# Zero-filling the DRAM scratch that carries the sheared key-bias windows, with the zero-fill semaphore total adjusted

A Trainium2 kernel in raw Bass, reviewed for correctness before it was run.

## The reference

~~~python
import numpy as np
import jax
import jax.numpy as jnp
def _softmax(x, axis=-1):
    return jax.nn.softmax(x, axis=axis)
def _gelu(x):
    return jax.nn.gelu(x, approximate=True)
def _silu(x):
    return jax.nn.silu(x)
def _sigmoid(x):
    return jax.nn.sigmoid(x)
def _layernorm(x, axis=-1, eps=1e-05):
    m = jnp.mean(x, axis=axis, keepdims=True)
    v = jnp.var(x, axis=axis, keepdims=True)
    return (x - m) / jnp.sqrt(v + eps)
def _scatter_add(tgt, idx, src, axis=0):
    return tgt.at[idx].add(src)
def _segment_sum(src, seg, n):
    return jax.ops.segment_sum(src, seg, n)
kernel_name = 'mk_prb_d1_jaxref_r8_d39e0a'
def setup_inputs(seed: int=0):
    np.random.seed(seed)
    _w = jnp.asarray
    def _L0_attn_setup():
        import jax, jax.numpy as jnp
        import numpy as np
        NUM_BUCKETS = 63
        def _rp_bucket(N):
            rel = jnp.arange(N)[None, :] - jnp.arange(N)[:, None]
            half = NUM_BUCKETS // 2
            return (jnp.clip(rel, -half, half) + half).astype(jnp.int32)
        key = jax.random.key(seed)
        ks = jax.random.split(key, 7)
        B, N, C, H = (4, 128, 128, 16)
        hd = C // H
        g = lambda k, shp, sc: jax.random.normal(k, shp, jnp.float32) * sc
        return {'x': g(ks[0], (B, N, C), 1.0), 'w_qkv': g(ks[1], (3 * C, C), C ** (-0.5)), 'w_proj': g(ks[2], (C, C), C ** (-0.5)), 'b_proj': jnp.zeros((C,), jnp.float32), 'rpe_q_table': g(ks[3], (H, hd, NUM_BUCKETS), 0.02), 'rpe_k_table': g(ks[4], (H, hd, NUM_BUCKETS), 0.02), 'rpe_v_table': g(ks[5], (H, NUM_BUCKETS, hd), 0.02)}
    _L0_attn_in = _L0_attn_setup()
    def _L0_ffn_setup():
        import jax, jax.numpy as jnp
        import numpy as np
        E = 64
        K = 6
        CAP = 64
        ROUTE_SCALE = 1.0
        key = jax.random.key(seed)
        ks = jax.random.split(key, 9)
        B, S, D, I = (2, 128, 128, 88)
        SI = 2 * I
        s = 0.02
        return {'x': jax.random.normal(ks[0], (B, S, D), jnp.float32), 'gate_w': jax.random.normal(ks[1], (E, D), jnp.float32) * s, 'gate_b': jnp.zeros((E,), jnp.float32), 'w1': jax.random.normal(ks[2], (E, I, D), jnp.float32) * s, 'w2': jax.random.normal(ks[3], (E, D, I), jnp.float32) * s, 'w3': jax.random.normal(ks[4], (E, I, D), jnp.float32) * s, 'ws1': jax.random.normal(ks[5], (SI, D), jnp.float32) * s, 'ws2': jax.random.normal(ks[6], (D, SI), jnp.float32) * s, 'ws3': jax.random.normal(ks[7], (SI, D), jnp.float32) * s}
    _L0_ffn_in = _L0_ffn_setup()
    _d = {'L0_attn_x': _L0_attn_in['x'], 'L0_attn_w_qkv': _L0_attn_in['w_qkv'], 'L0_attn_w_proj': _L0_attn_in['w_proj'], 'L0_attn_b_proj': _L0_attn_in['b_proj'], 'L0_attn_rpe_q_table': _L0_attn_in['rpe_q_table'], 'L0_attn_rpe_k_table': _L0_attn_in['rpe_k_table'], 'L0_attn_rpe_v_table': _L0_attn_in['rpe_v_table'], 'L0_ffn_gate_w': _L0_ffn_in['gate_w'], 'L0_ffn_gate_b': _L0_ffn_in['gate_b'], 'L0_ffn_w1': _L0_ffn_in['w1'], 'L0_ffn_w2': _L0_ffn_in['w2'], 'L0_ffn_w3': _L0_ffn_in['w3'], 'L0_ffn_ws1': _L0_ffn_in['ws1'], 'L0_ffn_ws2': _L0_ffn_in['ws2'], 'L0_ffn_ws3': _L0_ffn_in['ws3']}
    _x0 = _d['L0_attn_x']
    _d['L0_attn_x'] = jax.random.normal(jax.random.fold_in(jax.random.key(seed), 1), (4, 1024, 128), dtype=_x0.dtype)
    del _x0
    return _d
def reference(L0_attn_x, L0_attn_w_qkv, L0_attn_w_proj, L0_attn_b_proj, L0_attn_rpe_q_table, L0_attn_rpe_k_table, L0_attn_rpe_v_table, L0_ffn_gate_w, L0_ffn_gate_b, L0_ffn_w1, L0_ffn_w2, L0_ffn_w3, L0_ffn_ws1, L0_ffn_ws2, L0_ffn_ws3):
    def _L0_attn_ref(x, w_qkv, w_proj, b_proj, rpe_q_table, rpe_k_table, rpe_v_table):
        import jax, jax.numpy as jnp
        import numpy as np
        NUM_BUCKETS = 63
        def _rp_bucket(N):
            rel = jnp.arange(N)[None, :] - jnp.arange(N)[:, None]
            half = NUM_BUCKETS // 2
            return (jnp.clip(rel, -half, half) + half).astype(jnp.int32)
        B, N, C = x.shape
        H = rpe_k_table.shape[0]
        hd = C // H
        scale = hd ** (-0.5)
        qkv = (x @ w_qkv.T).reshape(B, N, 3, H, hd).transpose(2, 0, 3, 1, 4)
        q, k, v = (qkv[0] * scale, qkv[1], qkv[2])
        attn = jnp.einsum('bhid,bhjd->bhij', q, k)
        rp = _rp_bucket(N)
        idx = rp[None, None]
        qL = jnp.einsum('bhid,hdm->bhim', q, rpe_k_table)
        attn = attn + jnp.take_along_axis(qL, idx, axis=-1)
        kL = jnp.einsum('bhjd,hdm->bhjm', k * scale, rpe_q_table)
        attn = attn + jnp.swapaxes(jnp.take_along_axis(kL, idx, axis=-1), 2, 3)
        attn = jax.nn.softmax(attn, axis=-1)
        out = jnp.einsum('bhij,bhjd->bhid', attn, v)
        a_t = attn.transpose(2, 3, 0, 1)
        S = jax.vmap(lambda a, seg: jax.ops.segment_sum(a, seg, num_segments=NUM_BUCKETS))(a_t, rp)
        out = out + jnp.einsum('inbh,hnd->bhid', S, rpe_v_table)
        x_out = out.transpose(0, 2, 1, 3).reshape(B, N, C)
        return x_out @ w_proj.T + b_proj
    def _L0_ffn_ref(x, gate_w, gate_b, w1, w2, w3, ws1, ws2, ws3):
        import jax, jax.numpy as jnp
        import numpy as np
        E = 64
        K = 6
        CAP = 64
        ROUTE_SCALE = 1.0
        shape = x.shape
        D = shape[-1]
        xf = x.reshape(-1, D)
        T = xf.shape[0]
        scores = jax.nn.softmax(xf @ gate_w.T, axis=-1)
        _, idx = jax.lax.top_k(scores + gate_b, K)
        weights = jnp.take_along_axis(scores, idx, axis=1) * ROUTE_SCALE
        flat_e = idx.reshape(-1)
        order = jnp.argsort(flat_e)
        se = flat_e[order]
        counts = jnp.bincount(flat_e, length=E)
        starts = jnp.cumsum(counts) - counts
        pos = jnp.arange(T * K) - starts[se]
        tok = order // K
        xb = jnp.zeros((E, CAP, D), xf.dtype).at[se, pos].set(xf[tok], mode='drop')
        h = jax.nn.silu(jnp.einsum('ecd,eid->eci', xb, w1)) * jnp.einsum('ecd,eid->eci', xb, w3)
        yb = jnp.einsum('eci,edi->ecd', h, w2)
        valid = (pos < CAP).astype(xf.dtype)
        contrib = yb[se, jnp.minimum(pos, CAP - 1)]
        wf = weights.reshape(-1)[order] * valid
        y = jnp.zeros_like(xf).at[tok].add(contrib * wf[:, None])
        z = jax.nn.silu(xf @ ws1.T) * (xf @ ws3.T) @ ws2.T
        return (y + z).reshape(shape)
    x = L0_attn_x
    xn = _layernorm(x, axis=-1)
    x = x + _L0_attn_ref(xn, L0_attn_w_qkv, L0_attn_w_proj, L0_attn_b_proj, L0_attn_rpe_q_table, L0_attn_rpe_k_table, L0_attn_rpe_v_table) + _L0_ffn_ref(xn, L0_ffn_gate_w, L0_ffn_gate_b, L0_ffn_w1, L0_ffn_w2, L0_ffn_w3, L0_ffn_ws1, L0_ffn_ws2, L0_ffn_ws3)
    return x
_drawn_inputs = setup_inputs
def setup_inputs(seed=0):
    import zlib
    import numpy as np
    out = dict(_drawn_inputs(seed))
    spreads = {'L0_attn_b_proj': (0.0, 0.367), 'L0_ffn_gate_b': (0.0, 0.8)}
    factors = {'L0_attn_rpe_q_table': 39.96,
     'L0_attn_rpe_k_table': 64.0,
     'L0_attn_rpe_v_table': 16.493,
     'L0_ffn_gate_w': 8.0,
     'L0_ffn_w1': 8.0,
     'L0_ffn_w2': 8.0,
     'L0_ffn_w3': 8.0,
     'L0_ffn_ws1': 8.0,
     'L0_ffn_ws2': 8.0,
     'L0_ffn_ws3': 8.0}
    for name, (base, spread) in spreads.items():
        noise = np.random.default_rng([zlib.crc32(name.encode()), seed]).standard_normal(out[name].shape)
        drawn = base * np.exp(spread * noise) if base else spread * noise
        out[name] = jnp.asarray(drawn.astype(out[name].dtype))
    for name, factor in factors.items():
        out[name] = (out[name] * factor).astype(out[name].dtype)
    return out
~~~

## The kernel before

This version produced NaN or inf:

~~~text
NonfiniteError: aj_d has 5952 nan elements, 6.0546875%
~~~

Parts that the change does not touch are left out, as marked.

~~~python
from contextlib import ExitStack
import concourse.bass as bass
from concourse import mybir
F32 = mybir.dt.float32
BF16 = mybir.dt.bfloat16
I32 = mybir.dt.int32
ALU = mybir.AluOpType
ACT = mybir.ActivationFunctionType
AX = mybir.AxisListType
P = 128
COMBOS = 6
K_PART = [0, 0, 1, 1, 0, 2]
Q_PART = [0, 1, 0, 1, 2, 0]
TILE = 32
WIN = 3 * TILE
SPAN = 6 * TILE
REACH = SPAN + P - 1
VARS = 2
DIST = 4 * TILE - 1
ROW_M = 8
ROW_S = 11
ROW_L = 65
ROW_K = 73
ROWS = 71
IMAGE = ROWS - ROW_S
LOW = DIST - 1
DROW = 1024 + 128
SLOTS = 16
LAG = 6
PAIR = 2
CHUNKS = 4
PITCH = 1024 + TILE
BIG = 1.0e30
# ... lines 34 to 36 left out
def span(lo, hi, half):
    lo, hi = max(lo, 512 * half), min(hi, 512 * half + 512)
    return (lo, hi) if lo < hi else None
def value_variant(r):
# ... lines 41 to 48 left out
def program(nc, x, wqkvg, w_proj, b_proj, rk_far, rq_far, rk_dist, rq_dist, rv_rows, rv_far,
            gate_b, w13, w2, ws1, ws3, ws2, ident_c, tri_c, kconst_c, vmask_c, slot_c, out):
    B, N, C = x.shape
    T = B * N
    NB = T // P
    G = T // 512
    H = 16
    HD = C // H
    HEADS = B * H
    NJ = N // P
    E = gate_b.shape[1]
    I = w13.shape[3]
    QUADS = E // 4
    assert (T // 512) % 2 == 0 and QUADS % 2 == 0
    SC = float(HD) ** -0.5
    CAP = 64
    hm = 30
    LISTS = 25
    ctx = ExitStack()
    with ctx:
        def sb(name, shape, dt=F32):
            return ctx.enter_context(nc.sbuf_tensor(name, shape, dt))
        def sem(name):
            return ctx.enter_context(nc.semaphore(name))
        def dram(name, shape, dt=F32):
            return nc.dram_tensor(name, shape, dt, kind="Internal").ap()
# ... lines 75 to 78 left out
        toe_d = dram("toe_d", [H, REACH, HD])
        aj_d = dram("aj_d", [3, 4 * WIN * PITCH], BF16)
        xn_d = dram("xn_d", [T, C + E])
        acc_d = dram("acc_d", [T + P, C])
        yb_d = dram("yb_d", [E * CAP, C])
        X = sb("X", [P, NB, C])
        XNA = sb("XNA", [P, NB, C])
        VR = sb("VR", [P, B, NJ, H, HD])
        TV = sb("TV", [P, H, VARS, HD])
        PT = sb("PT", [P, TILE + NJ * N + TILE])
# ... lines 89 to 98 left out
        WT = sb("WT", [P, PAIR, 2 * N])
# ... lines 100 to 102 left out
        ajp = sb("ajp", [P, 3, NJ, P], BF16)
        eye3 = sb("eye3", [P, TILE], BF16)
        WP = sb("WP", [P, NJ, SPAN])
        TOE = sb("TOE", [P, SPAN, HD])
        Ym = sb("Ym", [P, 512])
        ysel = sb("ysel", [P, 2, HD])
        ymask = sb("ymask", [P, 8])
        Oev = sb("Oev", [P, 2, 256])
        mx = sb("mx", [TILE, 3, TILE])
        mparts = sb("mparts", [TILE, 3, TILE], BF16)
        rden = sb("rden", [P, 4, 2])
        ident = sb("ident", [P, P])
        zcol = sb("zcol", [P, 1])
        identb = sb("identb", [P, P], BF16)
        wp = sb("wp", [P, C])
        yg = sb("yg", [P, 6 * C])
        tiles = E // 2
        tok_i = sb("tok_i", [P, 3, tiles], I32)
        tok_f = sb("tok_f", [P, 4, tiles])
        tcol = sb("tcol", [P, NB])
        KT = sb("KT", [P, CAP + T // 8])
        lists = sb("lists", [P, CAP])
        slots = sb("slots", [E, CAP])
        ew = sb("ew", [P, 4 * 2 * I])
        ew2 = sb("ew2", [P, 4 * C])
        exb = sb("exb", [P, 2, C + E])
        LGt = sb("LG", [P, NB * E])
        LG = LGt[:, :].rearrange("p (a e) -> p a e", e=E)
        def cut(t, at, shape, dt=F32):
            n = 1
            for s in shape[1:]:
                n *= s
            w = n if dt == F32 else n // 2
            a = t[:, at:at + w]
            if dt != F32:
                a = a.bitcast(dt)
            names = " ".join("abcd"[:len(shape) - 1])
            kw = {"abcd"[k]: shape[k + 1] for k in range(len(shape) - 1)}
            return (a.rearrange(f"p ({names}) -> p {names}", **kw) if len(shape) > 2 else a), at + w
        at = 0
        QB = NB // 4
        RB, at = cut(ew2, 0, [P, QB, E])
        RV66, at = cut(ew, 0, [P, QB, E + 2])
        WPf = WP[:, :, :].rearrange("p a b -> p (a b)")
        TOEf = TOE[:, :, :].rearrange("p a b -> p (a b)")
        CF, fz = cut(PT, 0, [P, 512])
        QR, fz = cut(PT, fz, [P, 512])
        KR, CR = WPf[:, 0:512], WPf[:, 512:N]
        QP0, fz = cut(PT, fz, [P, 3, 512], BF16)
        QP = [QP0]
        KP = [cut(TOEf, 0, [P, 3, 512], BF16)[0]]
        CP = [cut(TOEf, 768, [P, 3, 512], BF16)[0]]
        QP1, fz = cut(PT, fz, [P, 3, 512], BF16)
        KP1, fz = cut(PT, fz, [P, 3, 512], BF16)
        CP1, fz = cut(PT, fz, [P, 3, 512], BF16)
        QP.append(QP1)
        KP.append(KP1)
        CP.append(CP1)
        KF, fz = cut(PT, fz, [P, 512])
        EX, fz = cut(PT, fz, [P, 2, 512])
        Z, fz = cut(PT, fz, [P, 1024])
        XT, fz = cut(PT, fz, [P, 2, 512])
        QF, fz = cut(PT, fz, [P, 512])
        assert fz <= TILE + NJ * N
        WTf = WT[:, :, :].rearrange("p a b -> p (a b)")
        CT = WTf[:, 2 * N:3 * N].rearrange("p (a n) -> p a n", a=2)
        WTb = WTf.bitcast(BF16).rearrange("p (r s j n) -> p r s j n", r=PAIR, s=4, j=NJ)
        at = 0
        HG, at = cut(WTf, at, [P, 2, 512])
        wq_s, at = cut(WTf, at, [P, 3 * C + E])
        ws1_s, at = cut(WTf, at, [P, 2 * I])
        ws3_s, at = cut(WTf, at, [P, 2 * I])
        ws2_s, at = cut(WTf, at, [P, 2, C])
        bp_s, at = cut(WTf, at, [P, C])
        cqk, at = cut(WTf, at, [P, 2, 2 * H])
        st6, at = cut(WTf, at, [P, NB, 6])
        mean, at = cut(WTf, at, [P, NB])
        rstd, at = cut(WTf, at, [P, NB])
        tmpn, at = cut(WTf, at, [P, 2, NB])
        assert at <= 3072
        ygf = yg[:, :]
        at = 0
        gb_s, at = cut(ygf, at, [P, E])
        trib, at = cut(ygf, at, [P, P], BF16)
        rmax, at = cut(ygf, at, [P, NB])
        rsum, at = cut(ygf, at, [P, NB])
        top8, at = cut(ygf, at, [P, NB, 8])
        pcol, at = cut(ygf, at, [P, 1])
        assert at <= 6 * C
        rvr_s = WPf[0:DIST, N:N + C]
        rev_s = WPf[:, N + C:N + 2 * C]
        vm_s = WPf[0:2, N + 2 * C:N + 2 * C + 2 * P]
        rvf_s = ew[0:2, 0:C]
        tres = exb[:, :, 0:P]
        tprt, _ = cut(ew2[:, :], 0, [P, 3, 2, P], BF16)
        XNAf = XNA[:, :, :].rearrange("p a b -> p (a b)")
        LGf = LGt[:, :]
        W13, W2, XB = [], [], []
        for t13, t2, tx in ((ew, ew2, exb[:, :, :].rearrange("p a c -> p (a c)")),
                            (XNAf[:, 0:2048], XNAf[:, 704:2048], XNAf[:, 1216:2048]),
                            (XNAf[:, 2048:4096], XNAf[:, 2752:4096], XNAf[:, 3264:4096]),
                            (LGf, LGf[:, 704:2048], LGf[:, 1216:2048]),
                            (ygf, WPf[:, 0:4 * C], WPf[:, 4 * C:7 * C])):
            W13.append(t13[:, 0:8 * I].rearrange("p (m w i) -> p m w i", w=2, i=I))
            W2.append(t2[:, 0:4 * C].rearrange("p (m c) -> p m c", c=C))
            XB.append(tx[:, 0:2 * (C + E)].rearrange("p (a c) -> p a c", c=C + E))
        SETS = len(W13)
        assert 8 * I == 704
        XBT = [TOEf[:, 256 * p:256 * p + 256] for p in range(2)]
        EH = [TOEf[0:I, 512 + 256 * p:768 + 256 * p] for p in range(2)]
        EG = [dq_e[0:I, 256 * p:256 * p + 256] for p in range(2)]
        EY = [dq_s[:, 512 * p:512 * p + 256].rearrange("p (a n) -> p a n", n=P) for p in range(2)]
        Y = XNA
        PS = ctx.enter_context(nc.psum_tensor("PS", [P, 8, 512], F32))
        MISC = PS[:, 6:8, :].rearrange("p a b -> p (a b)")
        w_in, x_in, c_in, tabs_in = sem("w_in"), sem("x_in"), sem("c_in"), sem("tabs_in")
        zero_set, zeros_out, ones_out, acc_zeroed, zcol_set = (
            sem("zero_set"), sem("zeros_out"), sem("ones_out"), sem("acc_zeroed"), sem("zcol_set"))
        psum_zeroed, pads_set = sem("psum_zeroed"), sem("pads_set")
        dve_step, cut_step = sem("dve_step"), sem("cut_step")
        bn_done, max_step, rden_ready = sem("bn_done"), sem("max_step"), sem("rden_ready")
        stats_ready, rstd_ready = sem("stats_ready"), sem("rstd_ready")
        xn_ready, c_half = sem("xn_ready"), sem("c_half")
        xt_psum, xt_ready, qk_psum, qf_ready, kf_ready = (
            sem("xt_psum"), sem("xt_ready"), sem("qk_psum"), sem("qf_ready"), sem("kf_ready"))
        vg_psum, vg_copied = sem("vg_psum"), sem("vg_copied")
        sh_psum, sh_silu, sh_ready, z_psum, z_added = (
            sem("sh_psum"), sem("sh_silu"), sem("sh_ready"), sem("z_psum"), sem("z_added"))
        c_psum, cf_ready, cqk_scaled = sem("c_psum"), sem("cf_ready"), sem("cqk_scaled")
        q_cut, k_cut, c_cut, stacks_out = sem("q_cut"), sem("k_cut"), sem("c_cut"), [sem("stacks_out0"), sem("stacks_out1")]
        tv_psum, tv_ready, tabs_cut, tabs_out = (
            sem("tv_psum"), sem("tv_ready"), sem("tabs_cut"), sem("tabs_out"))
        route_max, route_exp, scores_ready, key_ready, key_psum, key_read, lists_ready, lists_psum, tok_read, tok_ready, pt_free = (
            sem("route_max"), sem("route_exp"), sem("scores_ready"), sem("key_ready"), sem("key_psum"), sem("key_read"),
            sem("lists_ready"), sem("lists_psum"), sem("tok_read"), sem("tok_ready"), sem("pt_free"))
        exb_zeroed = sem("exb_zeroed")
        list_of, halves_ready, halves_in = sem("list_of"), sem("halves_ready"), sem("halves_in")
        rows_out, y_in, acc_added, acc_in = sem("rows_out"), [sem(f"y_in{n}") for n in range(4)], sem("acc_added"), sem("acc_in")
        rows1_in, rows2_in, qd_in, ka_in = sem("rows1_in"), sem("rows2_in"), sem("qd_in"), sem("ka_in")
        wt_in = [sem(f"wt_in{q}") for q in range(CHUNKS)]
        s1_ready, s1_read, s2_ready, s2_read = (
            sem("s1_ready"), sem("s1_read"), sem("s2_ready"), sem("s2_read"))
        top_ready, top_psum, top_read, mparts_ready, mrow_in = (
            sem("top_ready"), sem("top_psum"), sem("top_read"), sem("mparts_ready"), sem("mrow_in"))
        dq_psum, dq_copied, dq_out, dq_in = sem("dq_psum"), sem("dq_copied"), sem("dq_out"), sem("dq_in")
        aj_psum, aj_high, aj_copied, aj_mid, aj_parts, aj_out = (
            sem("aj_psum"), sem("aj_high"), sem("aj_copied"), sem("aj_mid"), sem("aj_parts"), sem("aj_out"))
        win_in, toe_in, toe_out = [sem("win_in0"), sem("win_in1")], sem("toe_in"), sem("toe_out")
        y_psum, ym_ready = sem("y_psum"), sem("ym_ready")
        v_ready, pv_done, o_copied, fin_psum, on_ready = (
            sem("v_ready"), sem("pv_done"), sem("o_copied"), sem("fin_psum"), sem("on_ready"))
        ex_T, ex_Tc, ex_h, ex_silu, ex_g, ex_y, ex_yc, ex_out = (
            sem("ex_T"), sem("ex_Tc"), sem("ex_h"),
            sem("ex_silu"), sem("ex_g"), sem("ex_y"), sem("ex_yc"), [sem("ex_out0"), sem("ex_out1")])
        w13_in = [sem(f"w13_in{k}") for k in range(SETS)]
        w2_in = [sem(f"w2_in{k}") for k in range(SETS)]
        xb_in = [sem(f"xb_in{k}") for k in range(SETS)]
        rel_done = sem("rel_done")
        y_added = sem("y_added")
        pj_T, pj_Tc, pj_y, pj_add, stored = (
            sem("pj_T"), sem("pj_Tc"), sem("pj_y"), sem("pj_add"), sem("stored"))
        def live(h, c):
            return c is None or 0 <= h < HEADS
        def iterations(eng, body):
            for h in range(-4, hm):
                body(0, h, True)
            yield
            for h in range(hm, HEADS + 2):
                body(0, h, True)
        def routing(h):
            q, j = divmod(h + 3, 7)
            return (q, j) if 0 <= q < 4 else (None, None)
        def fresh(h):
            return h % 2 == 0 or h == hm - 1
        def after(g, count, n=1):
            return not isinstance(g, int) or g + n < count
        def projected(h, s):
            early = G // 2
            return {(HEADS, 10): range(0, early // 2), (HEADS + 1, 0): range(early // 2, early),
                    (None, None): range(early, G)}.get((h, s), ())
        def load_w13(eng, e):
            k = e % SETS
            eng.dma_start(W13[k].rearrange("p (j a) w i -> p j (a w i)", j=2),
                          w13.rearrange("p (j m) w i -> p j m (w i)", j=2)[:, :, 2 * e:2 * e + 2, :].rearrange("p j a n -> p j (a n)")
                          ).then_inc(w13_in[k], 16)
        def load_w2(eng, e):
            k = e % SETS
            eng.dma_start(W2[k][0:I, :, :].rearrange("p (j a) c -> p j (a c)", j=2),
                          w2.rearrange("i (j m) c -> i j m c", j=2)[:, :, 2 * e:2 * e + 2, :].rearrange("i j a c -> i j (a c)")
                          ).then_inc(w2_in[k], 16)
        def place(h):
            pair, r = divmod(h, 2 * H)
            return 2 * pair + r % 2, r // 2
        def rows(t, offset, pattern):
            return bass.AP(t.tensor, offset, pattern)
        ROWS_IN = 16 * 2
        TABLES = 16 * 3
        WINDOWS = 16
        AJ_OUT = 16 * 3
        STORES = 16 * (2 * COMBOS + 4)
        ZEROS = 16 * 4
        ACC_ZEROS = 16 * ((T + P) // (2 * (C + E)))
        ROWS_OUT = 16 * (G + 4)
        block = ctx.enter_context(nc.Block())
        @block.sync
        def _(sp):
            def parts_out(dst, src, part, sem_):
                for n in range(0, COMBOS, 2):
                    a, b = part[n], part[n + 1]
                    s = src[:, a:a + 1, :].ap
                    view = bass.AP(src.tensor, src[:, a:a + 1, :].offset,
                                   [list(s[0]), [(b - a) * src.ap[1][0], 2], list(s[-1])])
                    sp.dma_start(dst[:, n:n + 2, :], view).then_inc(sem_, 16)
            def rows_out_of(img, tok, src, part, sem_):
                for n in range(COMBOS):
                    sp.dma_start(img[:, 0:COMBOS * HD, tok].rearrange("h (d n) t -> h d n t", n=COMBOS)[:, :, n, :],
                                 src[:, part[n], :]).then_inc(sem_, 16)
            xv = x.rearrange("b (j p) c -> p (b j) c", p=P)
            for g in range(4):
                n = NB // 4
                sp.dma_start(X[:, n * g:n * g + n, :], xv[:, n * g:n * g + n, :]).then_inc(x_in, 16)
            for dst, src in ((tres[:, 0, :], rk_dist), (tres[:, 1, :], rq_dist), (ident[:, :], ident_c)):
                sp.dma_start(dst, src).then_inc(tabs_in, 16)
            for dst, src in ((wq_s, wqkvg), (ws1_s, ws1), (ws3_s, ws3), (wp[:, :], w_proj),
                             (cqk[:, 0, :], rk_far), (cqk[:, 1, :], rq_far)):
                sp.dma_start(dst, src).then_inc(w_in, 16)
            sp.dma_start(ws2_s[0:I], ws2.rearrange("c i d -> i c d")).then_inc(w_in, 16)
            sp.dma_start(rvr_s, rv_rows.rearrange("m h d -> m (h d)")).then_inc(w_in, 16)
            sp.dma_start(rev_s, rows(ident_c, 3, [[1, P], [1, P]])).then_inc(w_in, 16)
            sp.dma_start(bp_s, b_proj.partition_broadcast(P)).then_inc(w_in, 16)
            sp.dma_start(gb_s, gate_b.partition_broadcast(P)).then_inc(w_in, 16)
            sp.dma_start(vm_s, vmask_c[:, 0:2 * P]).then_inc(w_in, 16)
            sp.dma_start(rvf_s, rv_far).then_inc(w_in, 16)
            sp.wait_ge(tabs_cut, 1)
            parts_out(tab_stack[:, :, 0, :], tprt[:, :, 0, :], K_PART, tabs_out)
            parts_out(tab_stack[:, :, 1, :], tprt[:, :, 1, :], Q_PART, tabs_out)
            sp.wait_ge(zero_set, 1)
            sp.wait_ge(tv_ready, 1)
            edge = (REACH - DIST) // 2
            sp.dma_start(toe_d[:, 0:edge, :].rearrange("h m d -> h (m d)"), Z[0:H, 0:edge * HD]).then_inc(toe_out, 16)
            sp.dma_start(rows(toe_d, (edge + DIST) * HD, [[8 * HD, edge // 8], [REACH * HD, H], [1, 8 * HD]]),
                         dq_e[0:edge // 8, :].rearrange("p (h x) -> p h x", h=H)).then_inc(toe_out, 16)
            sp.dma_start(toe_d[:, edge:edge + DIST, :].rearrange("h m d -> m h d"),
                         Ym[0:DIST, 0:C].rearrange("p (h d) -> p h d", h=H)).then_inc(toe_out, 16)
            for k in range(2):
                sp.dma_start(dq_d[k, :, 0:64], Z[:, 0:64]).then_inc(zeros_out, 16)
                sp.dma_start(dq_d[k, :, 64 + N:DROW], Z[:, 0:DROW - 64 - N]).then_inc(zeros_out, 16)
            sp.wait_ge(zcol_set, 1)
            sp.wait_ge(pads_set, 2)
            for half in range(2):
                tok = slice(half * (T // 2), (half + 1) * (T // 2))
                ones = Q2[0:H, :, :].rearrange("p a n -> p (a n)").unsqueeze(1).broadcast_to([H, 3, 2 * N])
                for img, row in ((q_img, 48), (q_img, 57), (k_img, 51), (k_img, 54)):
                    sp.dma_start(img[:, row:row + 3, tok], ones).then_inc(ones_out, 16)
            def stores(g, p, k2):
                tok = bass.ds(g * 512, 512)
                sp.wait_ge(q_cut, g + 1)
                rows_out_of(q_img, tok, QP[p], Q_PART, stacks_out[p])
                sp.wait_ge(k_cut, g + 1)
                rows_out_of(k_img, tok, KP[p], K_PART, stacks_out[p])
                sp.wait_ge(c_cut, g + 1)
                for m in range(2):
                    sp.dma_start(q_img[:, 51 + 3 * m:54 + 3 * m, tok], CP[p][16 * m:16 * m + 16, :, :]).then_inc(stacks_out[p], 16)
                    sp.dma_start(k_img[:, 48 + 9 * m:51 + 9 * m, tok], CP[p][32 + 16 * m:48 + 16 * m, :, :]).then_inc(stacks_out[p], 16)
            for g in range(G):
                stores(g, g % 2, g // 2)
            sp.wait_ge(zeros_out, ZEROS)
            for p in range(2):
                sp.wait_ge(stacks_out[p], STORES * (G // 2))
            sp.wait_ge(tabs_out, 96)
            sp.wait_ge(toe_out, 48)
            sp.wait_ge(ones_out, 16 * 8)
            sp.wait_ge(psum_zeroed, 1)
            def load_rows(h, Qx, Kx, rows_in):
                (b, hh), r = place(h), h % PAIR
                tok = slice(b * N, b * N + N)
                sp.dma_start(Qx[ROW_S:ROWS, r, :], q_img[hh, :, tok]).then_inc(rows_in, 16)
                sp.dma_start(Kx[ROW_S:ROWS, r, :], k_img[hh, :, tok]).then_inc(rows_in, 16)
            def load_dq(h):
                b, hh = place(h)
                tok = slice(b * N, b * N + N)
                wait(sp, dq_psum, h)
                sp.dma_start(Qd[0:48, :], q_img[hh, 0:48, tok]).then_inc(qd_in, 16)
                if h % 2 == 0:
                    sp.dma_start(tabq[0:48, :], tab_stack[hh * HD:hh * HD + HD, :, 0, :].rearrange("d n p -> (d n) p")).then_inc(qd_in, 16)
            def load_aj(h):
                b, hh = place(h)
                tok = slice(b * N, b * N + N)
                wait(sp, aj_psum, 2 * h)
                sp.dma_start(Ka[0:48, :], k_img[hh, 0:48, tok]).then_inc(ka_in, 16)
                if h % 2 == 0:
                    sp.dma_start(tabk[0:48, :], tab_stack[hh * HD:hh * HD + HD, :, 1, :].rearrange("d n p -> (d n) p")).then_inc(ka_in, 16)
            def load_distances(h):
                sp.wait_ge(dq_out, 16 * (h + 1))
                wait(sp, aj_parts, 2 * h)
                sp.dma_start(dq_s[:, :], rows(dq_d, (h % 2) * P * DROW + 1, [[DROW + 1, P], [1, N]])).then_inc(dq_in, 16)
            def load_windows(t, q):
                if not 0 <= t < HEADS:
                    return
                sp.wait_ge(aj_out, AJ_OUT * (t + 1))
                wait(sp, s2_ready, SLOTS * (t - 2) + 4 * q + 4)
                if t == 1:
                    sp.wait_ge(s1_ready, 4 * q + 1)
                shear = rows(aj_d, (t % 3) * 4 * WIN * PITCH + TILE - 1 + 2 * P * q, [[PITCH - 1, WIN], [WIN * PITCH, 4], [1, 2 * P]])
                sp.dma_start(WTb[0:WIN, t % PAIR, :, 2 * q:2 * q + 2, :].rearrange("p s j n -> p s (j n)"), shear).then_inc(wt_in[q], 16)
            def load_results(n):
                sp.dma_start(Y[:, 8 * n:8 * n + 8, :], yb_d[n * 1024:(n + 1) * 1024, :].rearrange("(a p) c -> p a c", p=P)).then_inc(y_in[n], 16)
            def iteration(i, c, peeled):
                h = 4 * i + c
                on = lambda n: (not peeled) or 0 <= c + n < HEADS
                if on(-1) and fresh(h - 1):
                    wait(sp, y_psum, h - 1)
                    own = toe_d[bass.ds(place(h - 1)[1], 1), 0:SPAN, :].rearrange("a v d -> a (v d)")
                    sp.dma_start(TOE[:, :, :].rearrange("p a b -> p (a b)"),
                                 rows(own, own.offset, [[HD, P], [1, SPAN * HD]])).then_inc(toe_in, 16)
                if h == hm:
                    load_distances(h + 3)
                load_windows(h + 1, 2)
                if on(0):
                    sp.wait_ge(mparts_ready, h + 1)
                    for n in range(3):
                        sp.dma_start(Q2[ROW_M + n:ROW_M + n + 1, h % PAIR, :].rearrange("p (c j) -> p c j", j=TILE),
                                     mparts[:, n, :]).then_inc(mrow_in, 16)
                if on(2):
                    if h + 1 >= 0:
                        sp.wait_ge(s1_ready, SLOTS * (h + 1) + 1)
                    load_rows(h + 2, Q1, K1, rows1_in)
                if on(4):
                    sp.wait_ge(dq_copied, h + 5)
                    wait(sp, aj_psum, 2 * (h + 3))
                    sp.dma_start(dq_d[h % 2, :, 64:64 + N], dq_e[:, :]).then_inc(dq_out, 16)
                load_windows(h + 1, 3)
                if on(1):
                    if h >= 0:
                        sp.wait_ge(s2_ready, SLOTS * h + 1)
                    load_rows(h + 1, Q2, K2, rows2_in)
                if on(5):
                    load_dq(h + 5)
                if on(4) and h + 4 > 0:
                    load_aj(h + 4)
                load_windows(h + 2, 0)
                if h - hm in (3, 9, 15):
                    load_results((h - hm + 3) // 6)
                if 0 <= h < (T + P) // (2 * (C + E)):
                    n = 2 * (C + E)
                    sp.wait_ge(exb_zeroed, 1)
                    sp.dma_start(acc_d.rearrange("(p a) c -> p (a c)", p=P)[:, n * h:n * h + n],
                                 exb[:, :, :].rearrange("p a c -> p (a c)")).then_inc(acc_zeroed, 16)
                if 0 <= h < G:
                    sp.dma_start(xn_d[h * 512:(h + 1) * 512, 0:C].rearrange("(a p) c -> p a c", p=P),
                                 XNA[:, 4 * h:4 * h + 4, :]).then_inc(rows_out, 16)
                if 0 <= h + 2 < 28 and (h + 2) % 7 == 0:
                    q = (h + 2) // 7
                    sp.wait_ge(scores_ready, q + 1)
                    sp.dma_start(xn_d[q * QB * P:(q + 1) * QB * P, C:C + E].rearrange("(a p) e -> p a e", p=P),
                                 LG[:, QB * q:QB * q + QB, :]).then_inc(rows_out, 16)
                if on(3):
                    t = h + 3
                    sp.wait_ge(aj_parts, 2 * t + 2)
                    if t > 2:
                        sp.wait_ge(s1_ready, SLOTS * (t - 3) + 13)
                    for part in range(3):
                        sp.dma_start(rows(aj_d, (t % 3) * 4 * WIN * PITCH + part * TILE * (PITCH - 1), [[WIN * PITCH, 4], [PITCH, TILE], [1, N]]),
                                     ajp[:, part, :, :].rearrange("p j d -> p (j d)")).then_inc(aj_out, 16)
                if on(4) and h != hm - 1:
                    load_distances(h + 4)
                if h in (13, 16):
                    sp.wait_ge(rows_out, 16 * (G + 3))
                    load_w13(sp, {13: 1, 16: 2}[h])
                    load_w2(sp, {13: 1, 16: 2}[h])
                if h == 22:
                    sp.wait_ge(rows_out, ROWS_OUT)
                    sp.wait_ge(key_ready, 4)
                    load_w13(sp, 3)
                    load_w2(sp, 3)
                if h == 24:
                    sp.wait_ge(key_psum, 4)
                    load_w13(sp, 0)
                    load_w2(sp, 0)
                load_windows(h + 2, 1)
            load_dq(0)
            load_aj(0)
            steps = iterations(sp, iteration)
            next(steps)
            sp.wait_ge(y_psum, hm - 1)
            load_w13(sp, SETS - 1)
            load_w2(sp, SETS - 1)
            for e in range(QUADS):
                if e + SETS < QUADS:
                    sp.wait_ge(ex_h, e + 1)
                    load_w13(sp, e + SETS)
                    sp.wait_ge(ex_y, e + 1)
                    load_w2(sp, e + SETS)
                sp.wait_ge(ex_yc, e + 1)
                sp.dma_start(yb_d[e * 4 * CAP:(e + 1) * 4 * CAP, :].rearrange("(a p) c -> p a c", p=P), EY[e % 2]
                             ).then_inc(ex_out[e % 2], 16)
            for p in range(2):
                sp.wait_ge(ex_out[p], 16 * (QUADS // 2))
            load_results(0)
            for _ in steps:
                pass
            sp.wait_ge(dq_out, 16 * HEADS)
            ov = out.rearrange("b (j p) c -> p (b j) c", p=P)
            for g in range(G):
                sp.wait_ge(pj_add, g + 1)
                sp.dma_start(ov[:, g * 4:g * 4 + 4, :], X[:, g * 4:g * 4 + 4, :]).then_inc(stored, 16)
            sp.wait_ge(stored, 16 * G)
        @block.gpsimd
        def _(pool):
            pool.memset(Z, 0.0).then_inc(zero_set, 1)
            pool.dma_start(trib, tri_c).then_inc(c_in, 16)
            pool.memset(Ka[:, :], 0.0)
            pool.memset(Q1[:, :, :], 0.0)
            pool.memset(Q2[:, :, :], 1.0)
            pool.memset(Qd[:, :], 0.0)
            pool.memset(tabq[:, :], 0.0)
            pool.memset(tabk[:, :], 0.0)
            for J in range(2):
                pool.memset(Vst[:, J, :, :, :], 1.0)
            pool.memset(zcol[:, :], 0.0).then_inc(zcol_set, 1)
            pool.sem_inc(pads_set, 1)
            pool.wait_ge(zcol_set, 1)
            zero_row = zcol[:, :].broadcast_to([P, 512])
            pool.wait_ge(c_in, 16)
            def group(g, p, k2):
                def gstep(ins, k):
                    ins.then_inc(cut_step, 1)
                    pool.wait_ge(cut_step, g * 4 + k)
                pool.wait_ge(kf_ready, g + 1)
                gstep(pool.tensor_tensor(KR, KF, KP[p][:, 0, :], ALU.subtract), 1)
                gstep(pool.tensor_tensor(KP[p][:, 1, :], KR, zero_row, ALU.add), 2)
                gstep(pool.tensor_tensor(KR, KR, KP[p][:, 1, :], ALU.subtract), 3)
                pool.tensor_tensor(KP[p][:, 2, :], KR, zero_row, ALU.add).then_inc(k_cut, 1)
                pool.wait_ge(c_half, g + 1)
                gstep(pool.tensor_tensor(CR[0:64, :], CR[0:64, :], CP[p][0:64, 1, :], ALU.subtract), 4)
                pool.tensor_tensor(CP[p][0:64, 2, :], CR[0:64, :], zero_row[0:64, :], ALU.add).then_inc(c_cut, 1)
            for g in range(G):
                group(g, g % 2, g // 2)
            def dispatch(e):
                k = e % SETS
                for a in range(2):
                    n = 2 * e + a
                    pool.indirect_dma_start(
                        out=XB[k][:, a, :], out_offset=None, in_=xn_d,
                        in_offset=bass.IndirectOffsetOnAxis(ap=tok_i[:, 0, n:n + 1], axis=0),
                        bounds_check=T - 1, oob_is_err=False,
                    ).then_inc(xb_in[k], 16)
            def combine(n, half):
# ... lines 551 to 556 left out
            def window(h, part):
# ... lines 558 to 560 left out
                base = PT[:, 4 * part * (N + P):4 * part * (N + P) + SPAN]
                src = rows(base, base.offset, [list(base.ap[0]), [N + P, 4], [1, SPAN]])
                pool.tensor_copy(WP[:, 4 * part:4 * part + 4, :], src).then_inc(win_in[part], 1)
            def iteration(i, c, peeled):
# ... lines 565 to 609 left out
        def _(pe):
# ... lines 611 to 673 left out
            def bias(bank, half, J, r):
                ins = None
                for s in range(4):
                    t = 4 * J + s
                    w = span(TILE * (t - 1), TILE * (t + 2), half)
                    w = w and (max(w[0], 0), min(w[1], N))
                    if w and w[0] < w[1]:
                        a = w[0] - TILE * (t - 1)
                        ins = mm(PS[TILE * s:TILE * s + TILE, bank, w[0] - 512 * half:w[1] - 512 * half],
                                 eye3[0:WIN, :], WTb[0:WIN, r, s, J, a:a + w[1] - w[0]], start=False)
                return ins
            gone = [0]
# ... lines 686 to 726 left out
            def values(h, J):
# ... lines 728 to 742 left out
                PTJ = PT[:, TILE + N * J:TILE + N * J + N].rearrange("p (t q x) -> p t q x", q=4, x=TILE)
# ... lines 744 to 751 left out
            def near():
                edges = [x for b in range(4) for x in ((b, -1), (20 + b, 1))]
                for b, k in [(4 + 8 * g + a, 0) for a in range(8) for g in range(2)] + edges:
                    g, a = divmod((b - 4) % 16, 8)
                    J0, J1 = max(0, -k), min(NJ, NJ - k)
                    ins = mm(PS[64 * g:64 * g + 64, 6, 64 * a + 8 * (J0 + k):64 * a + 8 * (J1 + k)],
                             TOE[:, SPAN - 8 * b - 8:SPAN - 8 * b, :].rearrange("p a b -> p (a b)"), WP[:, J0:J1, 8 * b:8 * b + 8],
# ... lines 759 to 777 left out
            def dq_free(h):
                wait(pe, dq_copied, min(h, HEADS))
            def aj_free(h):
                wait(pe, aj_copied, 2 * min(h, HEADS))
            def top_free(h):
                own(top_read, min(h, HEADS), 1)
            def fin_free(h):
                own(on_ready, min(h, HEADS), 1)
            def iteration(h, looped):
                on = lambda n: looped or 0 <= h + n < HEADS
                q_r, j_r = (None, None) if looped else routing(h)
                for s in range(SLOTS):
# ... lines 790 to 834 left out
                    if s == 8 and on(3):
# ... lines 836 to 842 left out
                        for part in range(2):
                            bank = 6 + part
                            for a in range(4):
                                J = 4 * part + a
# ... lines 847 to 849 left out
                            for a in range(4):
                                J = 4 * part + a
# ... lines 852 to 1085 left out
        def _(dve):
# ... lines 1087 to 1122 left out
            PER = 4
# ... lines 1124 to 1281 left out
            def iteration(i, c, peeled):
# ... lines 1283 to 1348 left out
                if c == -1:
                    dve.wait_ge(zeros_out, ZEROS)
                    dve.wait_ge(toe_out, 48)
                    for p in range(2):
# ... lines 1353 to 1383 left out
def kernel(**inputs):
# ... lines 1385 to 1388 left out
    H, HD, NBK = a["attn_rpe_q_table"].shape
    C = H * HD
    E, D = a["ffn_gate_w"].shape
    I = a["ffn_w1"].shape[1]
# ... lines 1393 to 1440 left out
    for name, v in arrays.items():
        v = np.ascontiguousarray(v)
        feed[f"in_{name}"] = v
        args.append(nc.dram_tensor(f"in_{name}", v.shape, mybir.dt.from_np(v.dtype), kind="ExternalInput").ap())
    out = nc.dram_tensor("out_0", a["attn_x"].shape, F32, kind="ExternalOutput").ap()
# ... lines 1446 to 1449 left out
~~~

## The change

The DRAM image `aj_d` is written in rows of 1024 elements at a pitch of 1056 and read back by a sheared pattern in contiguous runs of 256, so the last chunk runs into the padding between rows. The change clears all three slots of `aj_d` once during setup, using the zero tile `Z` viewed as bf16. Five more DMAs on the sync queue increment `zeros_out`, and `ZEROS` rises from four DMAs to nine, so the existing waits also cover the clearing.

~~~diff
--- before.py
+++ after.py
@@ -299,9 +299,9 @@
         TABLES = 16 * 3
         WINDOWS = 16
         AJ_OUT = 16 * 3
         STORES = 16 * (2 * COMBOS + 4)
-        ZEROS = 16 * 4
+        ZEROS = 16 * (4 + 5)
         ACC_ZEROS = 16 * ((T + P) // (2 * (C + E)))
         ROWS_OUT = 16 * (G + 4)
         block = ctx.enter_context(nc.Block())
         @block.sync
@@ -346,8 +346,12 @@
                          Ym[0:DIST, 0:C].rearrange("p (h d) -> p h d", h=H)).then_inc(toe_out, 16)
             for k in range(2):
                 sp.dma_start(dq_d[k, :, 0:64], Z[:, 0:64]).then_inc(zeros_out, 16)
                 sp.dma_start(dq_d[k, :, 64 + N:DROW], Z[:, 0:DROW - 64 - N]).then_inc(zeros_out, 16)
+            each = 3 * 4 * WIN * PITCH // P
+            for at in range(0, each, 2 * N):
+                n = min(2 * N, each - at)
+                sp.dma_start(rows(aj_d, at, [[each, P], [1, n]]), Z[:, :].bitcast(BF16)[:, 0:n]).then_inc(zeros_out, 16)
             sp.wait_ge(zcol_set, 1)
             sp.wait_ge(pads_set, 2)
             for half in range(2):
                 tok = slice(half * (T // 2), (half + 1) * (T // 2))
~~~

## The check

The check is the build for the chip, then a run in the instruction-level simulator with its race detector on. The run must end, and the outputs must be finite and agree with the reference within bounds. The ways it can end:

A. it passes
B. a data race: two accesses to the same memory (SBUF, PSUM or DRAM) that nothing orders, a PSUM bank conflict among them
C. a semaphore race: a wait that different increments can meet, or an increment or clear that is not ordered with a wait and can change what the wait sees
D. deadlock or hang: instructions wait on each other for ever, whether the build finds the cycle, the simulator stops, or the run times out
E. NaN or inf turns up in an output or on the way
F. wrong values: finite, but they differ from the reference by more than the check allows
G. a read of memory that was never written or still holds another tile's data, or an access out of bounds
H. the build refuses the kernel: no space, an operand or instruction that the hardware rules do not allow, or a check of the builder such as low-precision accumulation
I. the chip stops the program with an error

## The review, before the run

**Does it cover the reported NaN?** The report gives 5952 of 98304 elements. One `load_windows` DMA reads 96·4·256 = 98304. With p = 32·part + d, the source index is `part*33760 + d*1056 + (31 - d + j)`, while `aj_out` DMAs write only columns 0..1023 of each row. For q = 3, row d overruns by 31−d elements. The sum over d is 496, and 496·3 parts·4 groups = 5952, an exact match. So the only unwritten bytes are the pitch gap, `ajp` itself was finite, and chunks 0..2 never reach the gap.

**Size and bounds.** `aj_d` holds 3·4·96·1056 = 1216512 elements, and `each` = 9504 with no remainder. `range(0, 9504, 2048)` gives five trips, four of 2048 and one of 1312. The last index is 8192 + 127·9504 + 1311 = 1216511, so all three slots are fully covered. Source and destination are both [128, n] bf16.

**The source.** `Z` is 1024 fp32 wide, so its bf16 view is 2048 wide. `pool.memset(Z, 0.0).then_inc(zero_set, 1)` fills all of it, and `sp.wait_ge(zero_set, 1)` precedes the reads. `Z` occupies PT columns 5632..6655, and no other `cut` of PT overlaps it.

**Reuse of Z's bytes by the probabilities.** The sync engine passes `sp.wait_ge(zeros_out, ZEROS)` before any `load_rows`. Scores therefore follow the zero reads through the row semaphores. DVE has its own `dve.wait_ge(zeros_out, ZEROS)` at c == -1.

**Semaphore.** `zeros_out` receives 2·2 + 5 = 9 DMAs, or 144, equal to the new `ZEROS`. Both visible waits ask for the full total, so no partial mix of increments can satisfy them.

**Zero fill against data in `aj_d`.** The real writes come from the same engine after that wait. The Trainium skill's DMA page says queue order does not order two DMAs and that only the full completion count does. That is what the code uses.

**Slot reuse in `aj_d`.** The write for head t waits for `s1_ready` ≥ 16(t−3)+13. That should imply the last window chunk of head t−3 was consumed, provided the hidden score code waits on `wt_in[3]` before slot 12. `load_windows(h+2, 0)` waits for 48(h+3) on `aj_out` before the next head's writes are issued, so later increments cannot satisfy it early. Chunk 1 repeats a wait already met.

**Window buffers.** `WTb` alternates by t % 2. A chunk waits for `s2_ready` ≥ 16(t−2)+4q+4, which frees its two J blocks. For t = 1 that bound is not positive, and `s1_ready` ≥ 4q+1 supplies the order against head 0's chunk on the same `wt_in[q]`.

**Setup data under WT.** r = 0 covers `HG`, `wq_s`, `ws1_s`, `ws3_s` and most of `ws2_s`. The weights are PE operands, and PE's aj work for head 0 should follow its setup matmuls. Chunks 0..2 of head 0 already ran there without a report. r = 1 covers `bp_s`, `cqk` and the statistics, first overwritten by head 1's windows, which the earlier run never reached.

**Values.** The bias matmul reads at most columns a..95 of each 128-wide block, so the highest distance index is 31 + 95 = 126. Overrun elements land at n ≥ 97 and never enter the product. Zero there is harmless.

**Deadlock.** The new DMAs depend only on `zero_set` and earlier sync waits. Nothing they need waits on `zeros_out`.

**Names.** `at`, `n` and `each` are local to the sync function and are not captured by its helpers.

**Least trusted place.** The earlier run stopped at the first q = 3 window load. Everything after it is judged only from the visible waits, above all head 1's window loads over the setup remnants in r = 1.

Chances: A 0.73, B 0.08, C 0.03, D 0.03, E 0.02, F 0.05, G 0.03, H 0.02, I 0.01.

Forecast: A

## The result

The version passed the check. It also gave the right result on a Trainium2 chip.

## Why

The earlier run fixes what was missing. Its error counts 5952 NaN elements, 6.0546875%, which makes a read of 98304 elements. One `load_windows` DMA reads 96·4·256 = 98304.

For row 32·part + d, the shear reads columns 31 − d + 256q onward, 256 of them. The `aj_out` DMAs write columns 0..1023 of each row. Only q = 3 passes column 1023, by 31 − d elements. Summed over d that is 496, and 496·3·4 = 5952. The unwritten elements in that read all lay in the padding that `PITCH = 1024 + TILE` leaves between rows.

**Coverage.** `each = 3 * 4 * WIN * PITCH // P` is 1216512/128 = 9504 with no remainder. The loop makes five trips: four of 2048 and one of 1312. The last element written is 127·9504 + 8192 + 1311 = 1216511, the last of the three slots. Later heads reuse the slots, but their writes never land on the padding that is read, so one clear serves the whole run. Clearing only slot 0 would have brought the NaN back at the head in slot 1 (not run).

**Source.** `Z` is 1024 fp32 wide, so its bf16 view holds the 2048 elements that the longest trip needs. `pool.memset(Z, 0.0).then_inc(zero_set, 1)` fills it, and `sp.wait_ge(zero_set, 1)` stands before the reads in the sync stream.

**Zeros against real data.** Both are DMAs from the sync engine. The Trainium skill's page "DMA: Bandwidth & Descriptors" says that sharing a queue does not order two DMAs and that only the full completion count shows the data has landed. `sp.wait_ge(zeros_out, ZEROS)` supplies this: nine DMAs give 144, and `ZEROS = 16 * (4 + 5)` is 144.

Both sides of that equality matter. With the old `16 * 4`, any 64 increments would meet the wait. With the larger total and fewer DMAs, the sync engine would wait for ever. Neither was run.

**Reuse of Z's bytes.** `Z` lies in PT columns 5632..6655, which later hold probabilities. The sync engine issues no `load_rows` until all nine DMAs have finished, and the vector engine has its own `dve.wait_ge(zeros_out, ZEROS)` at `c == -1`. The code that writes PT later is left out, so the last link rests on the clean race-detector run.

**Numbers.** The zeros do not enter the result. In the second block of chunk 3 the overrun begins at column 97 + d. `bias` starts at `a = w[0] - TILE * (t - 1)` and its range is at most 96 wide and ends by column 95. The old NaN columns therefore lay outside the bias product; the clear makes the whole-block DMA a legal read.

**After the old stopping point.** `wait(sp, s2_ready, SLOTS * (t - 2) + 4 * q + 4)` frees a window buffer, and `sp.wait_ge(s1_ready, SLOTS * (t - 3) + 13)` frees a slot of `aj_d`. The earlier run could not vouch for these on later heads. The passing run found no fault there for these shapes.

**Not settled.** What `s1_ready` and `s2_ready` count is in code left out, as are the last readers of the setup data under WT. The runs show no fault there, but the reason cannot be read from the visible lines.

## On a chip

The simulator fills unwritten memory with NaN, and the earlier version's overrun would have read whatever DRAM held on a chip, so its fault alone says nothing of a chip result. For this version a simulator pass leaves open the real timing of DMAs in flight together, where the DMA skill page lets only a full completion count prove landing; the code waits for that count, and the chip run gave the right result.

## The review in hindsight

The forecast of A was right. The deciding step was the count in "**Does it cover the reported NaN?**": it rebuilt 5952 from the shear and the row padding, and so showed that the padding was the whole cause of that report and that the elements this read took from `ajp` were finite. The check that all three slots are covered to element 1216511, and the match of nine DMAs with 144, then closed the change itself.

The review also named its limit fairly: "Everything after it is judged only from the visible waits". The passing run settled the outcome there.

One small looseness: "Chunks 0..2 of head 0 already ran there without a report" is inferred from their earlier place in the sync stream. The printed error does not state it, and issue order on a queue is not completion. The forecast did not hang on it.

## What to carry to other kernels

When a strided or sheared read meets a padded DRAM image, count the elements that fall in the padding and compare the count with the one in the error; an exact match shows that the padding accounts for that report. It says nothing of faults after the stopping point, and whether a clear is the right repair depends also on whether the padding elements enter the result. When DMAs are added to a shared semaphore, count them over every loop trip and check that each wait meant to cover them all asks for the new full total, since queue order does not order a fill before a later write. Check also that the fill's source stays intact until that total is reached.
